# A change to a kernel

A Trainium2 kernel in raw Bass. Each change is traced through the code before it is run; then its result is given, and at the end why.

## The inputs

From the reference program:

~~~python
kernel_name = 'mk_rec_standalone_d1_rec_r8_8570af'
_drawn_inputs = setup_inputs
def setup_inputs(seed: int=0):
    np.random.seed(seed)
    _w = jnp.asarray
    def _rec_inputs():
        import jax
        import jax.numpy as jnp
        _rk = jax.random.key(seed)
        r_x = -0.000611745 + 1.00059 * jax.random.normal(jax.random.fold_in(_rk, 1), (512, 39, 32), jnp.float32)
        return r_x
    r_x = _rec_inputs()
    def _L0_rec_setup():
        import jax, jax.numpy as jnp
        import numpy as np
        LAYER_SIZE = [200, 200, 200]
        SPLIT_HALF = True
        key = jax.random.key(seed)
        ks = jax.random.split(key, 8)
        B, F0, D = (256, 39, 32)
        field_nums = [F0]
        for i, s in enumerate(LAYER_SIZE):
            field_nums.append(s // 2 if SPLIT_HALF and i != len(LAYER_SIZE) - 1 else s)
        inp = {'x': jax.random.normal(ks[0], (B, F0, D), dtype=jnp.float32)}
        for i, s in enumerate(LAYER_SIZE):
            fan_in = field_nums[i] * F0
            scale = float(np.sqrt(6.0 / (fan_in + s)))
            inp[f'W{i}'] = jax.random.uniform(ks[1 + i], (fan_in, s), dtype=jnp.float32, minval=-scale, maxval=scale)
            inp[f'b{i}'] = jnp.zeros((s,), dtype=jnp.float32)
        return inp
    _L0_rec_all = _L0_rec_setup()
    _L0_rec_in = {k: v for k, v in _L0_rec_all.items() if k in ('W0', 'W1', 'W2', 'b0', 'b1', 'b2')}
    del _L0_rec_all
    return {'r_x': r_x, 'L0_rec_W0': _L0_rec_in['W0'], 'L0_rec_W1': _L0_rec_in['W1'], 'L0_rec_W2': _L0_rec_in['W2'], 'L0_rec_b0': _L0_rec_in['b0'], 'L0_rec_b1': _L0_rec_in['b1'], 'L0_rec_b2': _L0_rec_in['b2']}
def setup_inputs(seed=0):
    import zlib
    import numpy as np
    out = dict(_drawn_inputs(seed))
    spreads = {'L0_rec_b0': (0.0, 0.1), 'L0_rec_b1': (0.0, 0.1), 'L0_rec_b2': (0.0, 0.1)}
    factors = {}
    for name, (base, spread) in spreads.items():
        noise = np.random.default_rng([zlib.crc32(name.encode()), seed]).standard_normal(out[name].shape)
        drawn = base * np.exp(spread * noise) if base else spread * noise
        out[name] = jnp.asarray(drawn.astype(out[name].dtype))
    for name, factor in factors.items():
        out[name] = (out[name] * factor).astype(out[name].dtype)
    return out
~~~

## The kernel

This version passes the check below. Parts that the changes do not touch are left out, as marked.

~~~python
from contextlib import ExitStack
import concourse.bass as bass
from concourse import mybir
F32 = mybir.dt.float32
F32R = mybir.dt.float32r
ALU = mybir.AluOpType
ACT = mybir.ActivationFunctionType
P = 128
B, F, D = 512, 39, 32
O = 200
HID = 100
T = P
TILES = B // P
UNITS = TILES * D
SHIFTS = 3
L0_ONES = SHIFTS * F
L0_ROWS = L0_ONES + 1
L0_PAIRS = (F + 1) // 2
L0_CHUNKS = -(-L0_PAIRS // SHIFTS)
XROWS = F + SHIFTS * L0_CHUNKS - 1
NEAR = 13
REST = F - NEAR
WRAP = 20
Q = 4
BLOCKS = 10
FIELDS = Q * BLOCKS
WRAP_BLOCKS = 5
X_BANKS = 3
X_PER_BANK = 4
X_STORES = 2 * Q
MAIN = 96
TAIL = HID - MAIN
CHUNKS = 31
GROUP = 8
GROUPS = 4
TAIL_M = 7
TAIL_CHUNKS = -(-F // TAIL_M)
TAIL_ROWS = TAIL_M * TAIL
ONES_ROW = MAIN + TAIL_ROWS
TAIL_AT = GROUP * (GROUPS - 1)
RING, HIGH_RING = 3, 4
PERIOD = 2 * GROUPS + 1
OUT_COLS = 4 * HID
PLACES = {0: (0, 1), 1: (1, 2), 2: (2, 4)}
HEAD, LOOP_END, LOOP = 5, D - 3, 4
def group_chunks(g):
    return min(GROUP, CHUNKS - GROUP * g)
def first(n):
    if isinstance(n, int):
        if n == 0:
            return 2
        return PERIOD * n - 2 - max(0, n - (UNITS - 2))
    return PERIOD * n - 2
def ended(n):
    return n + 3
def layers_ended(r, d):
    return (1, 2) if r == TILES - 1 and d >= D - 2 else (0, 2)
def cin_kernel(nc, r_x, W0, W1, W2, b0, b1, b2, out):
    x, w0 = r_x.tensor, W0.tensor
    xt = nc.dram_tensor("x_by_unit", [UNITS, XROWS, T], F32)
    w0c = nc.dram_tensor("w0_columns_again", [REST, REST + WRAP, O], F32)
    w0r = nc.dram_tensor("w0_rows_again", [REST + WRAP, REST, O], F32)
    xt_t, w0c_t, w0r_t = xt.ap().tensor, w0c.ap().tensor, w0r.ap().tensor
    with ExitStack() as ctx:
        def sb(name, shape, dt=F32):
            return ctx.enter_context(nc.sbuf_tensor(name, shape, dt))
        def banks(name, n):
            return ctx.enter_context(nc.psum_tensor(name, [P, n, 512], F32))
        def sem(name):
            return ctx.enter_context(nc.semaphore(name))
# ... lines 71 to 77 left out
        mixed = sb("mixed", [P, HID_END])
        hid = {2: mixed[:, HID2_AT:HID1_AT].rearrange("p (i g t) -> p i g t", i=2, t=T),
               1: mixed[:, HID1_AT:HID_END].rearrange("p (i g t) -> p i g t", i=2, t=T)}
        z = sb("z", [P, RING, GROUP * T])
        z_high = [sb(f"z_high{i}", [P, GROUP * T], F32R) for i in range(HIGH_RING)]
        z_low = [sb(f"z_low{i}", [P, GROUP * T], F32R) for i in range(RING)]
        s = sb("s", [P, 4, 2, P])
        half = sb("half", [P, 3, 2, HID])
        ident = s[:, 2, 0, :]
        direct = sb("direct", [P, 4, HID])
        acc = banks("acc", 3)
        turned = banks("turned", 1)
        x_turned = banks("x_turned", X_BANKS)
        x_in = sem("x_in")
        x_turned_in = sem("x_turned_in")
        xts_in = sem("xts_in")
# ... lines 94 to 97 left out
        XB_COUNT = [32, 32, 32, 32]
        pairs_w_in = sem("pairs_w_in")
        w_in = [sem(f"w_in{g}") for g in range(2 * GROUPS)]
        W_COUNT = [32] * (GROUPS - 1) + [16 * (2 + TAIL_M)]
# ... lines 102 to 108 left out
        w_high_done = sem("w_high_done")
        w_low_done = sem("w_low_done")
        product = sem("product")
        high = sem("high")
        low = sem("low")
        freed = sem("freed")
        half_in, half2_in = sem("half_in"), sem("half2_in")
        s_in, s2_in = sem("s_in"), sem("s2_in")
        tail_dup = sem("tail_dup")
        turned_in = sem("turned_in")
        hid_in = {l: sem(f"hid{l}_in") for l in (1, 2)}
        direct_in = sem("direct_in")
        o_out = [sem(f"o_out{l}") for l in range(3)]
        block = ctx.enter_context(nc.Block())
        def stage(l, g):
            home = xb[1][:, :, :].rearrange("p c t -> p (c t)") if (l, g // 2) == (1, 1) else mixed
            at, n = ((g + l - 1) % 2 if home is mixed else g % 2) * GROUP * O, group_chunks(g)
            return home[:, at:at + n * O].rearrange("p (c o) -> p c o", o=O)
        z_all = z[:, :, :].rearrange("p r e -> p (r e)")
        pair_w, pair_w2 = (z_all[:, i * L0_CHUNKS * O:(i + 1) * L0_CHUNKS * O].rearrange("p (c o) -> p c o", o=O) for i in range(2))
        def x_tile(r):
            return (xb[0][:, :, :].rearrange("p c t -> p (c t)") if r == 0 else mixed)[:, 0:FIELDS * D]
        def xts(r):
            return x_tile(r).rearrange("p (k t) -> p k t", t=T)
        def piece(l, g):
            return w_split[l][:, GROUP * g:GROUP * g + group_chunks(g), :]
# ... lines 135 to 152 left out
        def _(sp):
            def load_x(r):
                at = r * (P * F * D)
                tile = x_tile(r)
                sp.dma_start(tile[:, 0:F * D], bass.AP(x, at, [[F * D, P], [1, F * D]])).then_inc(x_in, 16)
                sp.dma_start(tile[:, F * D:FIELDS * D], bass.AP(x, at, [[F * D, P], [1, D]])).then_inc(x_in, 16)
            def store_x(r):
                sp.wait_ge(xts_in, X_BANKS * (r + 1))
                at = r * (D * XROWS * T)
                for q in range(Q):
                    part = xts(r)[D * q:D * (q + 1), :, :]
                    sp.dma_start(bass.AP(xt_t, at + q * T, [[XROWS * T, D], [Q * T, BLOCKS], [1, T]]), part).then_inc(xt_done, 16)
                    k = 1 if q == 0 else 0
                    sp.dma_start(bass.AP(xt_t, at + (F + Q * k + q) * T, [[XROWS * T, D], [Q * T, WRAP_BLOCKS - k], [1, T]]),
                                 part[:, k:WRAP_BLOCKS, :]).then_inc(xt_done, 16)
            def load_pairs(u):
                for k in range(SHIFTS):
                    at = slice(k * F, (k + 1) * F)
                    sp.dma_start(x_left[at, :], bass.AP(xt_t, u * (XROWS * T), [[T, F], [1, T]])).then_inc(pairs_in, 16)
                    sp.dma_start(x_right[at, :, :],
                                 bass.AP(xt_t, u * (XROWS * T) + k * T, [[T, F], [SHIFTS * T, L0_CHUNKS], [1, T]]))\
                      .then_inc(pairs_in, 16)
# ... lines 175 to 238 left out
            def send(l, r, n):
                a, b = PLACES[l]
                sp.wait_ge(direct_in, n + 2)
                sp.dma_start(bass.AP(out.tensor, r * (P * OUT_COLS) + a * HID, [[OUT_COLS, P], [1, (b - a) * HID]]),
                             direct[:, a:b, :].rearrange("p h o -> p (h o)")).then_inc(o_out[l], 16)
            def period(r, d, n):
                at = first(n)
                layer0 = layers_ended(r, d)[0] == 0
                at2 = at + GROUPS + (1 if layer0 else 0)
                if d == D - 1:
                    send(0, r, n - 1)
                if d == 1 and r > 0:
                    send(1, r - 1, n - 1)
                if d == 2 and r > 0:
                    send(2, r - 1, n - 1)
                if d == 2 and r < TILES - 1:
                    if r == 0:
                        sp.wait_ge(w_low_done, 1 + 2 * GROUPS)
                    load_x(r + 1)
                if not (r == TILES - 1 and d >= D - 3):
                    sp.wait_ge(product, at + GROUPS + 1)
                    load_pairs(n + 3)
                for g in range(GROUPS):
                    if not (r == TILES - 1 and d == D - 1):
                        sp.wait_ge(product, at2 + g + 1)
                        load_xb(n + 1, 1 - d % 2, g)
                if d == HEAD - 1 and r < TILES - 1:
                    store_x(r + 1)
                    sp.wait_ge(xt_done, 16 * X_STORES * (r + 2))
# ... lines 268 to 273 left out
                for d in range(LOOP_END, D):
                    period(r, d, r * D + d)
            send(1, TILES - 1, UNITS)
            send(2, TILES - 1, UNITS + 1)
            for l in range(3):
                sp.wait_ge(o_out[l], 16 * TILES)
        @block.gpsimd
        def _(pool):
            pool.sem_inc(freed, RING)
            nc.gpsimd.memset(ident, 0.0).then_inc(consts_step, 1)
            nc.gpsimd.memset(s[:, 0:2, 0, HID + TAIL_ROWS - TAIL:P], 1.0).then_inc(consts, 1)
            pool.wait_ge(consts_step, 1)
            nc.gpsimd.affine_select(out=ident, in_=ident, compare_op=ALU.not_equal, fill=1.0,
                                    base=0, pattern=[[-1, P]], channel_multiplier=1).then_inc(consts, 1)
        @block.vector
        def _(dve):
            def low_w(i, w, st):
                dve.wait_ge(w_high_done, i + 1)
                nc.vector.tensor_tensor(w[:, :, O:2 * O], st, w[:, :, 0:O].bitcast(F32), ALU.subtract).then_inc(w_low_done, 1)
            def low_piece(i, l, g):
                low_w(i, piece(l, g), stage(l, g))
            def stage_zeros(l):
                nc.vector.memset(stage(l, GROUPS - 1)[MAIN:P, :, :], 0.0).then_inc(stage_ready, 1)
            def ones(i):
                nc.vector.memset(xb[i][MAIN:P, TAIL_AT:CHUNKS, :], 1.0).then_inc(ones_set, 1)
            def slot_read(number):
                if not isinstance(number, int) or number >= RING:
                    dve.wait_ge(low, number - RING + 1)
            def product0(u, number, slot):
                slot_read(number)
                dve.wait_ge(pairs_in, 96 * (u + 1))
                left = x_left[0:L0_ROWS, :].unsqueeze(1).to_broadcast([L0_ROWS, L0_CHUNKS, T])
                dst = z[0:L0_ROWS, slot % RING, 0:L0_CHUNKS * T].rearrange("p (c t) -> p c t", t=T)
                nc.vector.tensor_tensor(dst, left, x_right[0:L0_ROWS, :, :], ALU.mult).then_inc(product, 1)
            def product12(layer, u, par, g, number, slot):
                slot_read(number)
                if g == 0:
                    dve.wait_ge(hid_in[layer], u + 1)
                if layer == 1:
                    dve.wait_ge(xb_in[g], XB_COUNT[g] * (u + 1))
                n = group_chunks(g)
                left = hid[layer][:, par, g, :].unsqueeze(1).to_broadcast([P, n, T])
                dst = z[:, slot % RING, 0:n * T].rearrange("p (c t) -> p c t", t=T)
                nc.vector.tensor_tensor(dst, left, xb[par][:, GROUP * g:GROUP * g + n, :], ALU.mult).then_inc(product, 1)
            def lows(number, slot, rows, n):
                dve.wait_ge(high, number + 1)
                dve.wait_ge(freed, number + 1)
                nc.vector.tensor_tensor(z_low[slot % RING][0:rows, 0:n * T], z[0:rows, slot % RING, 0:n * T],
                                        z_high[slot % HIGH_RING][0:rows, 0:n * T].bitcast(F32), ALU.subtract).then_inc(low, 1)
            def sums(a, b, step, added):
                dve.wait_ge(half_in, step)
                if added is not None:
                    dve.wait_ge(direct_in, added)
                nc.vector.tensor_tensor(s[:, a:b, :, 0:HID], acc[:, a:b, 0:O].rearrange("p l (h o) -> p l h o", o=HID),
                                        half[:, a:b, :, :], ALU.add).then_inc(s_in, 1)
            def sums2(u):
                dve.wait_ge(half2_in, u + 1)
                dve.wait_ge(direct_in, u + 3)
                nc.vector.tensor_tensor(s[:, 2:4, 1, 0:HID], acc[:, 2, 0:O].rearrange("p (h o) -> p h o", o=HID),
                                        half[:, 2, :, :], ALU.add).then_inc(s2_in, 1)
            def fresh(a, b):
                return nc.vector.tensor_scalar(direct[:, a:b, :], s[:, a:b, 1, 0:HID], 0.0, None, ALU.max)
            def add(a, b):
                return nc.vector.scalar_tensor_tensor(direct[:, a:b, :], s[:, a:b, 1, 0:HID], 0.0, direct[:, a:b, :], ALU.max, ALU.add)
            def directs(r, d, n):
                dve.wait_ge(s_in, ended(n - 1))
                dve.wait_ge(direct_in, n + 1)
                if not (r == 0 and d == 1):
                    dve.wait_ge(s2_in, n - 1)
                if d == D - 1:
                    if r < TILES - 1:
                        dve.wait_ge(o_out[0], 16 * (r + 1))
                        fresh(0, 1)
                    add(1, 4).then_inc(direct_in, 1)
                elif d == 1:
                    add(0, 1)
                    if r == 0:
                        fresh(1, 2).then_inc(direct_in, 1)
                    else:
                        dve.wait_ge(o_out[1], 16 * r)
                        fresh(1, 2)
                        add(2, 4).then_inc(direct_in, 1)
                elif d == 2:
                    add(0, 2)
                    if r > 0:
                        dve.wait_ge(o_out[2], 16 * r)
                    fresh(2, 4).then_inc(direct_in, 1)
                else:
                    add(0, 4).then_inc(direct_in, 1)
            nc.vector.memset(pair_w, 0.0).then_inc(cleared, 1)
            nc.vector.memset(pair_w2, 0.0).then_inc(cleared, 1)
            nc.vector.memset(x_left[MAIN:P, :], 1.0).then_inc(ones_l0, 1)
            nc.vector.memset(x_right[MAIN:P, :, :], 1.0).then_inc(ones_l0, 1)
            ones(0)
            stage_zeros(1)
# ... lines 369 to 371 left out
            low_w(0, w_split[0][0:L0_ROWS, :, :], pair_w[0:L0_ROWS, :, :])
            dve.wait_ge(w_low_done, 1)
            product0(0, 0, 0)
            lows(0, 0, L0_ROWS, L0_CHUNKS)
            low_piece(1, 1, 0)
            sums(0, 1, 1, None)
            low_piece(2, 1, 1)
            product0(1, 1, 1)
            at = first(0)
            product12(1, 0, 0, 0, at, at)
            lows(1, 1, L0_ROWS, L0_CHUNKS)
            dve.wait_ge(s_in, 1)
            fresh(0, 1).then_inc(direct_in, 1)
            product12(1, 0, 0, 1, at + 1, at + 1)
            lows(at, at, P, group_chunks(0))
            low_piece(3, 1, 2)
            sums(0, 1, 2, 1)
            product12(1, 0, 0, 2, at + 2, at + 2)
            lows(at + 1, at + 1, P, group_chunks(1))
            low_piece(4, 1, 3)
            dve.wait_ge(w_low_done, 5)
            ones(1)
            product12(1, 0, 0, 3, at + 3, at + 3)
            lows(at + 2, at + 2, P, group_chunks(2))
            dve.wait_ge(s_in, 2)
            dve.wait_ge(direct_in, 1)
            add(0, 1).then_inc(direct_in, 1)
# ... lines 399 to 401 left out
            low_piece(6, 2, 1)
            dve.wait_ge(w_low_done, 7)
            stage_zeros(2)
            def period(r, d, n, base, sl):
                par = d % 2
                second, final = (r, d) == (0, 1), (r, d) == (TILES - 1, D - 1)
                a, b = layers_ended(r, d)
                def slot(p):
                    return sl + p
                product12(1, n, par, 0, base, slot(0))
                if second:
                    lows(base - 1, slot(-1), L0_ROWS, L0_CHUNKS)
                else:
                    lows(base - 1, slot(-1), P, group_chunks(3))
                product12(1, n, par, 1, base + 1, slot(1))
                lows(base, slot(0), P, group_chunks(0))
                if second:
                    sums(0, 2, ended(0), 2)
                product12(1, n, par, 2, base + 2, slot(2))
                lows(base + 1, slot(1), P, group_chunks(1))
                product12(1, n, par, 3, base + 3, slot(3))
                if second:
                    low_piece(7, 2, 2)
                lows(base + 2, slot(2), P, group_chunks(2))
                if not second:
                    sums2(n - 2)
                directs(r, d, n)
                q = 4
                if a == 0:
                    product0(n + 2, base + 4, slot(4))
                    lows(base + 3, slot(3), P, group_chunks(3))
                    q = 5
                if second:
                    low_piece(8, 2, 3)
                product12(2, n - 1, 1 - par, 0, base + q, slot(q))
                if a == 0:
                    lows(base + 4, slot(4), L0_ROWS, L0_CHUNKS)
                else:
                    lows(base + 3, slot(3), P, group_chunks(3))
                product12(2, n - 1, 1 - par, 1, base + q + 1, slot(q + 1))
                lows(base + q, slot(q), P, group_chunks(0))
                product12(2, n - 1, 1 - par, 2, base + q + 2, slot(q + 2))
                lows(base + q + 1, slot(q + 1), P, group_chunks(1))
                if final:
                    sums(a, b, ended(n), n + 2)
                product12(2, n - 1, 1 - par, 3, base + q + 3, slot(q + 3))
                lows(base + q + 2, slot(q + 2), P, group_chunks(2))
                if not final:
                    sums(a, b, ended(n), n + 2)
            for r in range(TILES):
                for d in range(1 if r == 0 else 0, HEAD):
                    n = r * D + d
# ... lines 454 to 460 left out
            at = first(UNITS)
            lows(at - 1, at - 1, P, group_chunks(3))
            product12(2, UNITS - 1, 1, 0, at, at)
            sums2(UNITS - 2)
            for g in range(1, GROUPS):
                product12(2, UNITS - 1, 1, g, at + g, at + g)
                lows(at + g - 1, at + g - 1, P, group_chunks(g - 1))
            lows(at + 3, at + 3, P, group_chunks(3))
            dve.wait_ge(s_in, ended(UNITS - 1))
            dve.wait_ge(s2_in, UNITS - 1)
            dve.wait_ge(direct_in, UNITS + 1)
            add(1, 4).then_inc(direct_in, 1)
            sums2(UNITS - 1)
            dve.wait_ge(s2_in, UNITS)
            dve.wait_ge(direct_in, UNITS + 2)
            add(2, 4).then_inc(direct_in, 1)
        @block.scalar
        def _(act):
            def highs(number, slot, rows, n):
                act.wait_ge(freed, number + 1 - (HIGH_RING - RING))
                act.wait_ge(product, number + 1)
                nc.scalar.activation(z_high[slot % HIGH_RING][0:rows, 0:n * T], z[0:rows, slot % RING, 0:n * T], ACT.Copy).then_inc(high, 1)
            def second_half(a, b, last):
                act.wait_ge(freed, RING + last + 1)
                nc.scalar.activation(half[:, a:b, :, :], acc[:, a:b, O:2 * O].rearrange("p l (h o) -> p l h o", o=HID), ACT.Copy)\
                  .then_inc(half_in, 1)
            def second_half2(last):
                act.wait_ge(freed, RING + last + 1)
                nc.scalar.activation(half[:, 2, :, :], acc[:, 2, O:2 * O].rearrange("p (h o) -> p h o", o=HID), ACT.Copy)\
                  .then_inc(half2_in, 1)
            def dup(a, b, step):
                act.wait_ge(s_in, step)
                nc.scalar.activation(s[:, a:b, 0, HID:HID + TAIL_ROWS - TAIL].rearrange("p l (j q) -> p l j q", q=TAIL),
                                     s[:, a:b, 0, MAIN:HID].unsqueeze(2).to_broadcast([P, b - a, TAIL_M - 1, TAIL]), ACT.Copy).then_inc(tail_dup, 1)
            def hidden(l, u, par, step):
                h, t = hid[l + 1][:, par, :, :], turned[:, 0, l * P:(l + 1) * P]
                act.wait_ge(turned_in, step)
                nc.scalar.activation(h[0:MAIN, :, :], t[0:MAIN, :].unsqueeze(1).to_broadcast([MAIN, GROUPS, T]), ACT.Relu)
                nc.scalar.activation(h[MAIN:P, GROUPS - 1, :], t[MAIN:P, :], ACT.Relu)
                for g in range(GROUPS - 1):
                    last = nc.scalar.activation(h[MAIN:P, g, :], t[32 * g:32 * (g + 1), :], ACT.Relu)
                last.then_inc(hid_in[l + 1], 1)
            def turned_x(r, bank):
                n = min(X_PER_BANK, BLOCKS - X_PER_BANK * bank)
                act.wait_ge(x_turned_in, X_BANKS * (r + 1))
                nc.scalar.activation(xts(r)[:, X_PER_BANK * bank:X_PER_BANK * bank + n, :],
                                     x_turned[:, bank, 0:n * T].rearrange("p (k t) -> p k t", t=T), ACT.Copy).then_inc(xts_in, 1)
            def high_w(w, st):
                nc.scalar.activation(w[:, :, 0:O], st, ACT.Copy).then_inc(w_high_done, 1)
            def high_piece(l, g):
                act.wait_ge(w_in[GROUPS * (l - 1) + g], W_COUNT[g])
                high_w(piece(l, g), stage(l, g))
            for bank in range(X_BANKS):
                turned_x(0, bank)
            act.wait_ge(pair_sum, 1)
            high_w(w_split[0][0:L0_ROWS, :, :], pair_w[0:L0_ROWS, :, :])
            highs(0, 0, L0_ROWS, L0_CHUNKS)
            high_piece(1, 0)
            second_half(0, 1, 0)
            act.wait_ge(consts, 2)
            dup(0, 1, 1)
            high_piece(1, 1)
            hidden(0, 0, 0, 1)
            highs(1, 1, L0_ROWS, L0_CHUNKS)
            at = first(0)
            highs(at, at, P, group_chunks(0))
            high_piece(1, 2)
            second_half(0, 1, 1)
            dup(0, 1, 2)
            highs(at + 1, at + 1, P, group_chunks(1))
            high_piece(1, 3)
# ... lines 532 to 537 left out
            def period(r, d, n, base, sl):
                par = d % 2
                second, final = (r, d) == (0, 1), (r, d) == (TILES - 1, D - 1)
                turn = d == HEAD - 1 and r < TILES - 1
                a, b = layers_ended(r, d)
                def slot(p):
                    return sl + p
                highs(base, slot(0), P, group_chunks(0))
                if second:
                    second_half(0, 2, base - 1)
                highs(base + 1, slot(1), P, group_chunks(1))
                if second:
                    dup(0, 2, ended(0))
                highs(base + 2, slot(2), P, group_chunks(2))
                if second:
                    high_piece(2, 2)
                    act.wait_ge(w_low_done, 8)
                else:
                    second_half2(base - 1)
                hidden(1, n - 1, 1 - par, ended(n - 1))
                highs(base + 3, slot(3), P, group_chunks(3))
                q = 4
                if a == 0:
                    highs(base + 4, slot(4), L0_ROWS, L0_CHUNKS)
                    q = 5
                if not final:
                    hidden(0, n + 1, 1 - par, ended(n - 1))
                if second:
                    high_piece(2, 3)
                highs(base + q, slot(q), P, group_chunks(0))
                if turn:
                    for bank in range(X_BANKS):
                        turned_x(r + 1, bank)
                highs(base + q + 1, slot(q + 1), P, group_chunks(1))
                if final:
                    second_half(a, b, base + q - 1)
                highs(base + q + 2, slot(q + 2), P, group_chunks(2))
                if final:
                    dup(a, b, ended(n))
                else:
                    second_half(a, b, base + q - 1)
                highs(base + q + 3, slot(q + 3), P, group_chunks(3))
                if not final:
                    dup(a, b, ended(n))
            for r in range(TILES):
                for d in range(1 if r == 0 else 0, HEAD):
                    n = r * D + d
# ... lines 585 to 590 left out
                    period(r, d, n, first(n), first(n))
            at = first(UNITS)
            hidden(1, UNITS - 1, 1, ended(UNITS - 1))
            second_half2(at - 1)
            for g in range(GROUPS):
                highs(at + g, at + g, P, group_chunks(g))
            second_half2(at + 3)
        @block.tensor
        def _(pe):
            def multiply(layer, number, slot, g=0):
                c0, n = (0, L0_CHUNKS) if layer == 0 else (GROUP * g, group_chunks(g))
                rows, chunks = (L0_ROWS, L0_CHUNKS) if layer == 0 else (P, CHUNKS)
                a = acc[:, layer, :]
                pe.wait_ge(low, number + 1)
                for c in range(c0, c0 + n):
                    tok = slice((c - c0) * T, (c - c0 + 1) * T)
                    w = w_split[layer][0:rows, c, :]
                    nc.tensor.matmul(a[:, 0:2 * O], z_high[slot % HIGH_RING][0:rows, tok], w, start=(c == 0), stop=False, skip_group_check=True)
                    last = nc.tensor.matmul(a[:, 0:O], z_low[slot % RING][0:rows, tok], w[:, 0:O], start=False, stop=(c == chunks - 1),
                                            skip_group_check=True)
                last.then_inc(freed, 1)
            def transpose(a, b, step):
                pe.wait_ge(tail_dup, step)
                if a == 0 and not (isinstance(step, int) and step < 2):
                    pe.wait_ge(hid_in[1], step - 1)
                if b == 2 and not (isinstance(step, int) and step < 4):
                    pe.wait_ge(hid_in[2], step - 3)
                for l in range(a, b):
                    last = nc.tensor.transpose(turned[:, 0, l * P:(l + 1) * P], s[:, l, 0, :], ident)
                last.then_inc(turned_in, 1)
            def turn_x(r):
                pe.wait_ge(x_in, 32 * (r + 1))
                if r > 0:
                    pe.wait_ge(xts_in, X_BANKS * r)
                for k in range(BLOCKS):
                    bank, j = k // X_PER_BANK, k % X_PER_BANK
                    t = nc.tensor.transpose(x_turned[:, bank, j * T:(j + 1) * T], x_tile(r)[:, k * P:(k + 1) * P], ident)
                    if j == X_PER_BANK - 1 or k == BLOCKS - 1:
                        t.then_inc(x_turned_in, 1)
            pe.wait_ge(consts, 2)
            turn_x(0)
            pe.wait_ge(w_low_done, 1)
            multiply(0, 0, 0)
            transpose(0, 1, 1)
            pe.wait_ge(s_in, 1)
            multiply(0, 1, 1)
            at = first(0)
            for g in range(GROUPS):
                pe.wait_ge(w_low_done, 2 + g)
                multiply(1, at + g, at + g, g)
                if g == 0:
                    transpose(0, 1, 2)
            multiply(0, at + GROUPS, at + GROUPS)
            def period(r, d, n, base, sl):
                second, final = (r, d) == (0, 1), (r, d) == (TILES - 1, D - 1)
                a, b = layers_ended(r, d)
                def slot(p):
                    return sl + p
                pe.wait_ge(s_in, ended(n - 1))
                multiply(1, base, slot(0), 0)
                multiply(1, base + 1, slot(1), 1)
                if second:
                    transpose(0, 2, ended(0))
                if d == HEAD - 1 and r < TILES - 1:
                    turn_x(r + 1)
                multiply(1, base + 2, slot(2), 2)
                multiply(1, base + 3, slot(3), 3)
                q = 4
                if a == 0:
                    multiply(0, base + 4, slot(4))
                    q = 5
                if not second:
                    pe.wait_ge(s2_in, n - 1)
                for g in range(GROUPS):
                    if second:
                        pe.wait_ge(w_low_done, 2 + GROUPS + g)
                    if final and g == GROUPS - 1:
                        transpose(a, b, ended(n))
                    multiply(2, base + q + g, slot(q + g), g)
                if not final:
                    transpose(a, b, ended(n))
            for r in range(TILES):
                for d in range(1 if r == 0 else 0, HEAD):
                    n = r * D + d
# ... lines 675 to 679 left out
                    n = r * D + d
                    period(r, d, n, first(n), first(n))
            at = first(UNITS)
            pe.wait_ge(s2_in, UNITS - 1)
            for g in range(GROUPS):
                multiply(2, at + g, at + g, g)
_INS = ["r_x", "L0_rec_W0", "L0_rec_W1", "L0_rec_W2", "L0_rec_b0", "L0_rec_b1", "L0_rec_b2"]
_OUTS = [((B, OUT_COLS), "float32")]
def kernel(**inputs):
    import numpy as _np
    import concourse.bacc as _bacc
    from concourse import mybir as _mybir
    from concourse.bass_utils import run_bass_kernel_spmd as _run
    nc = _bacc.Bacc("TRN2", target_bir_lowering=False, num_devices=1)
    arrays, args = {}, []
    for name in _INS:
        a = _np.ascontiguousarray(inputs[name])
        arrays[f"in_{name}_dram"] = a
        args.append(nc.dram_tensor(f"in_{name}_dram", a.shape, _mybir.dt.from_np(a.dtype), kind="ExternalInput").ap())
    for i, (shape, dtype) in enumerate(_OUTS):
        dt = _mybir.dt.from_np(_np.dtype(dtype))
        args.append(nc.dram_tensor(f"out_{i}_dram", shape, dt, kind="ExternalOutput").ap())
    cin_kernel(nc, *args)
    r = _run(nc, [arrays], core_ids=[0])
    return r.results[0]["out_0_dram"]
~~~

## The check

Each version is built for the chip and then run in the instruction-level simulator with its race detector on. The run must end, and the outputs must be finite and agree with the reference within bounds. A version can fail by a data race, a semaphore race, a deadlock, NaN or inf, wrong values, a read of memory that it has not written, or a refusal by the build. The simulator fills memory that was never written with NaN and refuses most reads of bytes that still belong to an earlier tile.

## Change 1, to the kernel above

~~~diff
--- before.py
+++ after.py
@@ -25,7 +25,7 @@
 BLOCKS = 10
 FIELDS = Q * BLOCKS
 WRAP_BLOCKS = 5
-X_BANKS = 3
+X_PARTS = 3
 X_PER_BANK = 4
 X_STORES = 2 * Q
 MAIN = 96
@@ -54,7 +54,11 @@
 def ended(n):
     return n + 3
 def layers_ended(r, d):
-    return (1, 2) if r == TILES - 1 and d >= D - 2 else (0, 2)
+    if (r, d) == (0, 0):
+        return 0, 2
+    if r == TILES - 1 and d >= D - 2:
+        return 1, (2 if d == D - 1 else 3)
+    return 0, 3
 def cin_kernel(nc, r_x, W0, W1, W2, b0, b1, b2, out):
     x, w0 = r_x.tensor, W0.tensor
     xt = nc.dram_tensor("x_by_unit", [UNITS, XROWS, T], F32)
@@ -81,13 +85,16 @@
         z = sb("z", [P, RING, GROUP * T])
         z_high = [sb(f"z_high{i}", [P, GROUP * T], F32R) for i in range(HIGH_RING)]
         z_low = [sb(f"z_low{i}", [P, GROUP * T], F32R) for i in range(RING)]
-        s = sb("s", [P, 4, 2, P])
+        s = sb("s", [P, 3, 2, P])
         half = sb("half", [P, 3, 2, HID])
-        ident = s[:, 2, 0, :]
+        ident = sb("ident", [P, P])[:, :]
         direct = sb("direct", [P, 4, HID])
-        acc = banks("acc", 3)
+        both = banks("acc", 6)
+        acc = [both[:, 0:3, :], both[:, 3:6, :]]
         turned = banks("turned", 1)
-        x_turned = banks("x_turned", X_BANKS)
+        x_turned = banks("x_turned", 1)
+        def x_part(r, part):
+            return acc[1][:, part, :] if r == 0 else x_turned[:, 0, :]
         x_in = sem("x_in")
         x_turned_in = sem("x_turned_in")
         xts_in = sem("xts_in")
@@ -112,8 +119,8 @@
         high = sem("high")
         low = sem("low")
         freed = sem("freed")
-        half_in, half2_in = sem("half_in"), sem("half2_in")
-        s_in, s2_in = sem("s_in"), sem("s2_in")
+        half_in = sem("half_in")
+        s_in = sem("s_in")
         tail_dup = sem("tail_dup")
         turned_in = sem("turned_in")
         hid_in = {l: sem(f"hid{l}_in") for l in (1, 2)}
@@ -157,7 +164,7 @@
                 sp.dma_start(tile[:, 0:F * D], bass.AP(x, at, [[F * D, P], [1, F * D]])).then_inc(x_in, 16)
                 sp.dma_start(tile[:, F * D:FIELDS * D], bass.AP(x, at, [[F * D, P], [1, D]])).then_inc(x_in, 16)
             def store_x(r):
-                sp.wait_ge(xts_in, X_BANKS * (r + 1))
+                sp.wait_ge(xts_in, X_PARTS * (r + 1))
                 at = r * (D * XROWS * T)
                 for q in range(Q):
                     part = xts(r)[D * q:D * (q + 1), :, :]
@@ -274,7 +281,7 @@
                 for d in range(LOOP_END, D):
                     period(r, d, r * D + d)
             send(1, TILES - 1, UNITS)
-            send(2, TILES - 1, UNITS + 1)
+            send(2, TILES - 1, UNITS + 2)
             for l in range(3):
                 sp.wait_ge(o_out[l], 16 * TILES)
         @block.gpsimd
@@ -320,31 +327,30 @@
                 dve.wait_ge(freed, number + 1)
                 nc.vector.tensor_tensor(z_low[slot % RING][0:rows, 0:n * T], z[0:rows, slot % RING, 0:n * T],
                                         z_high[slot % HIGH_RING][0:rows, 0:n * T].bitcast(F32), ALU.subtract).then_inc(low, 1)
-            def sums(a, b, step, added):
+            def sums(a, b, par, step, added):
                 dve.wait_ge(half_in, step)
                 if added is not None:
                     dve.wait_ge(direct_in, added)
-                nc.vector.tensor_tensor(s[:, a:b, :, 0:HID], acc[:, a:b, 0:O].rearrange("p l (h o) -> p l h o", o=HID),
+                nc.vector.tensor_tensor(s[:, a:b, :, 0:HID],
+                                        acc[par][:, a:b, 0:O].rearrange("p l (h o) -> p l h o", o=HID),
                                         half[:, a:b, :, :], ALU.add).then_inc(s_in, 1)
-            def sums2(u):
-                dve.wait_ge(half2_in, u + 1)
-                dve.wait_ge(direct_in, u + 3)
-                nc.vector.tensor_tensor(s[:, 2:4, 1, 0:HID], acc[:, 2, 0:O].rearrange("p (h o) -> p h o", o=HID),
-                                        half[:, 2, :, :], ALU.add).then_inc(s2_in, 1)
+            def places(a, b):
+                return direct[:, a:b, :], (s[:, a:b, 1, 0:HID] if b <= 2 else s[:, 2, :, 0:HID])
             def fresh(a, b):
-                return nc.vector.tensor_scalar(direct[:, a:b, :], s[:, a:b, 1, 0:HID], 0.0, None, ALU.max)
+                to, new = places(a, b)
+                return nc.vector.tensor_scalar(to, new, 0.0, None, ALU.max)
             def add(a, b):
-                return nc.vector.scalar_tensor_tensor(direct[:, a:b, :], s[:, a:b, 1, 0:HID], 0.0, direct[:, a:b, :], ALU.max, ALU.add)
+                to, new = places(a, b)
+                return nc.vector.scalar_tensor_tensor(to, new, 0.0, to, ALU.max, ALU.add)
             def directs(r, d, n):
                 dve.wait_ge(s_in, ended(n - 1))
                 dve.wait_ge(direct_in, n + 1)
-                if not (r == 0 and d == 1):
-                    dve.wait_ge(s2_in, n - 1)
                 if d == D - 1:
                     if r < TILES - 1:
                         dve.wait_ge(o_out[0], 16 * (r + 1))
                         fresh(0, 1)
-                    add(1, 4).then_inc(direct_in, 1)
+                    add(1, 2)
+                    add(2, 4).then_inc(direct_in, 1)
                 elif d == 1:
                     add(0, 1)
                     if r == 0:
@@ -359,7 +365,8 @@
                         dve.wait_ge(o_out[2], 16 * r)
                     fresh(2, 4).then_inc(direct_in, 1)
                 else:
-                    add(0, 4).then_inc(direct_in, 1)
+                    add(0, 2)
+                    add(2, 4).then_inc(direct_in, 1)
             nc.vector.memset(pair_w, 0.0).then_inc(cleared, 1)
             nc.vector.memset(pair_w2, 0.0).then_inc(cleared, 1)
             nc.vector.memset(x_left[MAIN:P, :], 1.0).then_inc(ones_l0, 1)
@@ -374,7 +381,7 @@
             product0(0, 0, 0)
             lows(0, 0, L0_ROWS, L0_CHUNKS)
             low_piece(1, 1, 0)
-            sums(0, 1, 1, None)
+            sums(0, 1, 0, 1, None)
             low_piece(2, 1, 1)
             product0(1, 1, 1)
             at = first(0)
@@ -385,7 +392,7 @@
             product12(1, 0, 0, 1, at + 1, at + 1)
             lows(at, at, P, group_chunks(0))
             low_piece(3, 1, 2)
-            sums(0, 1, 2, 1)
+            sums(0, 1, 1, 2, 1)
             product12(1, 0, 0, 2, at + 2, at + 2)
             lows(at + 1, at + 1, P, group_chunks(1))
             low_piece(4, 1, 3)
@@ -406,6 +413,7 @@
                 par = d % 2
                 second, final = (r, d) == (0, 1), (r, d) == (TILES - 1, D - 1)
                 a, b = layers_ended(r, d)
+                last_a, last_b = layers_ended(*((r, d - 1) if d else (r - 1, D - 1)))
                 def slot(p):
                     return sl + p
                 product12(1, n, par, 0, base, slot(0))
@@ -415,20 +423,18 @@
                     lows(base - 1, slot(-1), P, group_chunks(3))
                 product12(1, n, par, 1, base + 1, slot(1))
                 lows(base, slot(0), P, group_chunks(0))
-                if second:
-                    sums(0, 2, ended(0), 2)
                 product12(1, n, par, 2, base + 2, slot(2))
+                sums(last_a, last_b, 1 - par, ended(n - 1), n + 1)
                 lows(base + 1, slot(1), P, group_chunks(1))
                 product12(1, n, par, 3, base + 3, slot(3))
                 if second:
                     low_piece(7, 2, 2)
                 lows(base + 2, slot(2), P, group_chunks(2))
-                if not second:
-                    sums2(n - 2)
-                directs(r, d, n)
                 q = 4
                 if a == 0:
                     product0(n + 2, base + 4, slot(4))
+                directs(r, d, n)
+                if a == 0:
                     lows(base + 3, slot(3), P, group_chunks(3))
                     q = 5
                 if second:
@@ -443,11 +449,9 @@
                 product12(2, n - 1, 1 - par, 2, base + q + 2, slot(q + 2))
                 lows(base + q + 1, slot(q + 1), P, group_chunks(1))
                 if final:
-                    sums(a, b, ended(n), n + 2)
+                    sums(a, b, par, ended(n), n + 2)
                 product12(2, n - 1, 1 - par, 3, base + q + 3, slot(q + 3))
                 lows(base + q + 2, slot(q + 2), P, group_chunks(2))
-                if not final:
-                    sums(a, b, ended(n), n + 2)
             for r in range(TILES):
                 for d in range(1 if r == 0 else 0, HEAD):
                     n = r * D + d
@@ -461,18 +465,21 @@
             at = first(UNITS)
             lows(at - 1, at - 1, P, group_chunks(3))
             product12(2, UNITS - 1, 1, 0, at, at)
-            sums2(UNITS - 2)
+            dve.wait_ge(s_in, UNITS + 2)
+            dve.wait_ge(direct_in, UNITS + 1)
+            add(1, 2).then_inc(direct_in, 1)
             for g in range(1, GROUPS):
                 product12(2, UNITS - 1, 1, g, at + g, at + g)
+                if g == 1:
+                    sums(2, 3, 1, UNITS + 3, None)
                 lows(at + g - 1, at + g - 1, P, group_chunks(g - 1))
             lows(at + 3, at + 3, P, group_chunks(3))
-            dve.wait_ge(s_in, ended(UNITS - 1))
-            dve.wait_ge(s2_in, UNITS - 1)
-            dve.wait_ge(direct_in, UNITS + 1)
-            add(1, 4).then_inc(direct_in, 1)
-            sums2(UNITS - 1)
-            dve.wait_ge(s2_in, UNITS)
+            dve.wait_ge(s_in, UNITS + 3)
             dve.wait_ge(direct_in, UNITS + 2)
+            add(2, 4).then_inc(direct_in, 1)
+            sums(2, 3, 0, UNITS + 4, UNITS + 3)
+            dve.wait_ge(s_in, UNITS + 4)
+            dve.wait_ge(direct_in, UNITS + 3)
             add(2, 4).then_inc(direct_in, 1)
         @block.scalar
         def _(act):
@@ -480,14 +487,10 @@
                 act.wait_ge(freed, number + 1 - (HIGH_RING - RING))
                 act.wait_ge(product, number + 1)
                 nc.scalar.activation(z_high[slot % HIGH_RING][0:rows, 0:n * T], z[0:rows, slot % RING, 0:n * T], ACT.Copy).then_inc(high, 1)
-            def second_half(a, b, last):
+            def second_half(a, b, par, last):
                 act.wait_ge(freed, RING + last + 1)
-                nc.scalar.activation(half[:, a:b, :, :], acc[:, a:b, O:2 * O].rearrange("p l (h o) -> p l h o", o=HID), ACT.Copy)\
+                nc.scalar.activation(half[:, a:b, :, :], acc[par][:, a:b, O:2 * O].rearrange("p l (h o) -> p l h o", o=HID), ACT.Copy)\
                   .then_inc(half_in, 1)
-            def second_half2(last):
-                act.wait_ge(freed, RING + last + 1)
-                nc.scalar.activation(half[:, 2, :, :], acc[:, 2, O:2 * O].rearrange("p (h o) -> p h o", o=HID), ACT.Copy)\
-                  .then_inc(half2_in, 1)
             def dup(a, b, step):
                 act.wait_ge(s_in, step)
                 nc.scalar.activation(s[:, a:b, 0, HID:HID + TAIL_ROWS - TAIL].rearrange("p l (j q) -> p l j q", q=TAIL),
@@ -500,23 +503,23 @@
                 for g in range(GROUPS - 1):
                     last = nc.scalar.activation(h[MAIN:P, g, :], t[32 * g:32 * (g + 1), :], ACT.Relu)
                 last.then_inc(hid_in[l + 1], 1)
-            def turned_x(r, bank):
-                n = min(X_PER_BANK, BLOCKS - X_PER_BANK * bank)
-                act.wait_ge(x_turned_in, X_BANKS * (r + 1))
-                nc.scalar.activation(xts(r)[:, X_PER_BANK * bank:X_PER_BANK * bank + n, :],
-                                     x_turned[:, bank, 0:n * T].rearrange("p (k t) -> p k t", t=T), ACT.Copy).then_inc(xts_in, 1)
+            def turned_x(r, part):
+                n = min(X_PER_BANK, BLOCKS - X_PER_BANK * part)
+                act.wait_ge(x_turned_in, X_PARTS * r + part + 1)
+                nc.scalar.activation(xts(r)[:, X_PER_BANK * part:X_PER_BANK * part + n, :],
+                                     x_part(r, part)[:, 0:n * T].rearrange("p (k t) -> p k t", t=T), ACT.Copy).then_inc(xts_in, 1)
             def high_w(w, st):
                 nc.scalar.activation(w[:, :, 0:O], st, ACT.Copy).then_inc(w_high_done, 1)
             def high_piece(l, g):
                 act.wait_ge(w_in[GROUPS * (l - 1) + g], W_COUNT[g])
                 high_w(piece(l, g), stage(l, g))
-            for bank in range(X_BANKS):
-                turned_x(0, bank)
+            for part in range(X_PARTS):
+                turned_x(0, part)
             act.wait_ge(pair_sum, 1)
             high_w(w_split[0][0:L0_ROWS, :, :], pair_w[0:L0_ROWS, :, :])
             highs(0, 0, L0_ROWS, L0_CHUNKS)
             high_piece(1, 0)
-            second_half(0, 1, 0)
+            second_half(0, 1, 0, 0)
             act.wait_ge(consts, 2)
             dup(0, 1, 1)
             high_piece(1, 1)
@@ -525,7 +528,7 @@
             at = first(0)
             highs(at, at, P, group_chunks(0))
             high_piece(1, 2)
-            second_half(0, 1, 1)
+            second_half(0, 1, 1, 1)
             dup(0, 1, 2)
             highs(at + 1, at + 1, P, group_chunks(1))
             high_piece(1, 3)
@@ -540,45 +543,44 @@
                 second, final = (r, d) == (0, 1), (r, d) == (TILES - 1, D - 1)
                 turn = d == HEAD - 1 and r < TILES - 1
                 a, b = layers_ended(r, d)
+                last_a, last_b = layers_ended(*((r, d - 1) if d else (r - 1, D - 1)))
                 def slot(p):
                     return sl + p
                 highs(base, slot(0), P, group_chunks(0))
-                if second:
-                    second_half(0, 2, base - 1)
                 highs(base + 1, slot(1), P, group_chunks(1))
-                if second:
-                    dup(0, 2, ended(0))
+                second_half(last_a, last_b, 1 - par, base - 1)
                 highs(base + 2, slot(2), P, group_chunks(2))
+                if last_b > 2:
+                    dup(last_a, 2, ended(n - 1))
+                else:
+                    dup(0, 2, ended(n - 1))
                 if second:
                     high_piece(2, 2)
                     act.wait_ge(w_low_done, 8)
-                else:
-                    second_half2(base - 1)
                 hidden(1, n - 1, 1 - par, ended(n - 1))
                 highs(base + 3, slot(3), P, group_chunks(3))
                 q = 4
                 if a == 0:
                     highs(base + 4, slot(4), L0_ROWS, L0_CHUNKS)
                     q = 5
-                if not final:
+                if last_a == 0:
                     hidden(0, n + 1, 1 - par, ended(n - 1))
+                if turn:
+                    turned_x(r + 1, 0)
                 if second:
                     high_piece(2, 3)
                 highs(base + q, slot(q), P, group_chunks(0))
+                highs(base + q + 1, slot(q + 1), P, group_chunks(1))
                 if turn:
-                    for bank in range(X_BANKS):
-                        turned_x(r + 1, bank)
-                highs(base + q + 1, slot(q + 1), P, group_chunks(1))
+                    turned_x(r + 1, 1)
                 if final:
-                    second_half(a, b, base + q - 1)
+                    second_half(a, b, par, base + q - 1)
                 highs(base + q + 2, slot(q + 2), P, group_chunks(2))
                 if final:
                     dup(a, b, ended(n))
-                else:
-                    second_half(a, b, base + q - 1)
                 highs(base + q + 3, slot(q + 3), P, group_chunks(3))
-                if not final:
-                    dup(a, b, ended(n))
+                if turn:
+                    turned_x(r + 1, 2)
             for r in range(TILES):
                 for d in range(1 if r == 0 else 0, HEAD):
                     n = r * D + d
@@ -591,16 +593,16 @@
                     period(r, d, n, first(n), first(n))
             at = first(UNITS)
             hidden(1, UNITS - 1, 1, ended(UNITS - 1))
-            second_half2(at - 1)
+            second_half(2, 3, 1, at - 1)
             for g in range(GROUPS):
                 highs(at + g, at + g, P, group_chunks(g))
-            second_half2(at + 3)
+            second_half(2, 3, 0, at + 3)
         @block.tensor
         def _(pe):
-            def multiply(layer, number, slot, g=0):
+            def multiply(layer, par, number, slot, g=0):
                 c0, n = (0, L0_CHUNKS) if layer == 0 else (GROUP * g, group_chunks(g))
                 rows, chunks = (L0_ROWS, L0_CHUNKS) if layer == 0 else (P, CHUNKS)
-                a = acc[:, layer, :]
+                a = acc[par][:, layer, :]
                 pe.wait_ge(low, number + 1)
                 for c in range(c0, c0 + n):
                     tok = slice((c - c0) * T, (c - c0 + 1) * T)
@@ -618,57 +620,60 @@
                 for l in range(a, b):
                     last = nc.tensor.transpose(turned[:, 0, l * P:(l + 1) * P], s[:, l, 0, :], ident)
                 last.then_inc(turned_in, 1)
-            def turn_x(r):
+            def turn_x(r, part):
                 pe.wait_ge(x_in, 32 * (r + 1))
                 if r > 0:
-                    pe.wait_ge(xts_in, X_BANKS * r)
-                for k in range(BLOCKS):
-                    bank, j = k // X_PER_BANK, k % X_PER_BANK
-                    t = nc.tensor.transpose(x_turned[:, bank, j * T:(j + 1) * T], x_tile(r)[:, k * P:(k + 1) * P], ident)
-                    if j == X_PER_BANK - 1 or k == BLOCKS - 1:
-                        t.then_inc(x_turned_in, 1)
+                    pe.wait_ge(xts_in, X_PARTS * r + part)
+                for k in range(X_PER_BANK * part, min(BLOCKS, X_PER_BANK * (part + 1))):
+                    j = k % X_PER_BANK
+                    last = nc.tensor.transpose(x_part(r, part)[:, j * T:(j + 1) * T], x_tile(r)[:, k * P:(k + 1) * P], ident)
+                last.then_inc(x_turned_in, 1)
             pe.wait_ge(consts, 2)
-            turn_x(0)
+            for part in range(X_PARTS):
+                turn_x(0, part)
             pe.wait_ge(w_low_done, 1)
-            multiply(0, 0, 0)
+            multiply(0, 0, 0, 0)
             transpose(0, 1, 1)
+            pe.wait_ge(xts_in, X_PARTS)
+            multiply(0, 1, 1, 1)
             pe.wait_ge(s_in, 1)
-            multiply(0, 1, 1)
             at = first(0)
             for g in range(GROUPS):
                 pe.wait_ge(w_low_done, 2 + g)
-                multiply(1, at + g, at + g, g)
+                multiply(1, 0, at + g, at + g, g)
                 if g == 0:
                     transpose(0, 1, 2)
-            multiply(0, at + GROUPS, at + GROUPS)
+            multiply(0, 0, at + GROUPS, at + GROUPS)
             def period(r, d, n, base, sl):
                 second, final = (r, d) == (0, 1), (r, d) == (TILES - 1, D - 1)
+                par = d % 2
+                turn = d == HEAD - 1 and r < TILES - 1
                 a, b = layers_ended(r, d)
+                last_a, last_b = layers_ended(*((r, d - 1) if d else (r - 1, D - 1)))
                 def slot(p):
                     return sl + p
-                pe.wait_ge(s_in, ended(n - 1))
-                multiply(1, base, slot(0), 0)
-                multiply(1, base + 1, slot(1), 1)
-                if second:
-                    transpose(0, 2, ended(0))
-                if d == HEAD - 1 and r < TILES - 1:
-                    turn_x(r + 1)
-                multiply(1, base + 2, slot(2), 2)
-                multiply(1, base + 3, slot(3), 3)
+                pe.wait_ge(s_in, ended(n - 2))
+                multiply(1, par, base, slot(0), 0)
+                transpose(last_a, 2, ended(n - 1))
+                multiply(1, par, base + 1, slot(1), 1)
+                if turn:
+                    turn_x(r + 1, 0)
+                multiply(1, par, base + 2, slot(2), 2)
+                multiply(1, par, base + 3, slot(3), 3)
+                if turn:
+                    turn_x(r + 1, 1)
                 q = 4
                 if a == 0:
-                    multiply(0, base + 4, slot(4))
+                    multiply(0, par, base + 4, slot(4))
                     q = 5
-                if not second:
-                    pe.wait_ge(s2_in, n - 1)
                 for g in range(GROUPS):
                     if second:
                         pe.wait_ge(w_low_done, 2 + GROUPS + g)
                     if final and g == GROUPS - 1:
                         transpose(a, b, ended(n))
-                    multiply(2, base + q + g, slot(q + g), g)
-                if not final:
-                    transpose(a, b, ended(n))
+                    multiply(2, par, base + q + g, slot(q + g), g)
+                    if turn and g == 0:
+                        turn_x(r + 1, 2)
             for r in range(TILES):
                 for d in range(1 if r == 0 else 0, HEAD):
                     n = r * D + d
@@ -680,9 +685,9 @@
                     n = r * D + d
                     period(r, d, n, first(n), first(n))
             at = first(UNITS)
-            pe.wait_ge(s2_in, UNITS - 1)
+            pe.wait_ge(s_in, UNITS + 1)
             for g in range(GROUPS):
-                multiply(2, at + g, at + g, g)
+                multiply(2, 0, at + g, at + g, g)
 _INS = ["r_x", "L0_rec_W0", "L0_rec_W1", "L0_rec_W2", "L0_rec_b0", "L0_rec_b1", "L0_rec_b2"]
 _OUTS = [((B, OUT_COLS), "float32")]
 def kernel(**inputs):
~~~

### Trace

1. Hunks in order.
 - `X_BANKS` becomes `X_PARTS`, and `layers_ended` now returns ranges that reach 3.
 - `s` has 3 layers and `ident` gets its own buffer. PSUM becomes `acc` 6 banks (two sets of 3), `turned` 1, `x_turned` 1. `x_part` lends acc[1] for r=0.
 - `half2_in` and `s2_in` go. `store_x` is renamed inside, and the last `send` waits one count later.
 - DVE: `sums` takes a parity, `places` is new, `sums2` goes, and `sums` moves into the next period. `directs` follows `product0`, and the tail is rewritten.
 - ACT: `second_half` and `dup` move a period later, and `turned_x` is split into parts.
 - PE: `multiply` takes a parity, the transpose moves after the first layer-1 multiply, and `turn_x` is split.

2. Space. `s` falls by 1024 bytes per partition and `ident` adds 512. PSUM is 6+1+1 = 8 banks of 2 KiB, the full 16 KiB. It fits.

3. Is `ident` filled before use? GpSimd does memset, waits `consts_step`, then affine_select; with the memset of `s[:, 0:2, 0, 124:128]`, `consts` reaches 2. PE waits for 2 first. Closed.

4. Start-up banks. `turn_x(0, part)` writes acc[1] banks 0, 1, 2, and ACT copies each after `x_turned_in` 1, 2, 3. The first accumulation into acc[1] is `multiply(0, 1, 1, 1)`, behind `pe.wait_ge(xts_in, X_PARTS)` = 3. Copies go in place: part 0 writes columns 0:512, which PE has read, while PE reads 512:1024. Acc[0] layer 0 is rewritten by number 6 after `s_in` 1. No overlap.

5. Start-up counts. `sums(0,1,0,1,None)` gives `s_in` 1 from acc[0]; `sums(0,1,1,2,1)` gives 2 from acc[1], matched by `second_half(0,1,1,1)`. Period n then raises `half_in`, `s_in` and `tail_dup` to n+2. `direct_in` is 2 before period 1 and n+2 after period n. The waits `ended(n-1)` = n+2 and `n + 1` agree.

6. Can PE overwrite a bank still being read? Period n writes acc[n%2] after `s_in >= ended(n-2)` = n+1. That count comes from the sum issued in period n-1, which reads acc of period n-2, the same parity. The ACT read precedes it through `half_in`. n=1: count 2, acc[1] layer 0 read. n=2: count 3. n=127: count 128. Up to period 126, ACT and DVE otherwise read the opposite parity, in different banks.

7. Are `half` and `s` safe to overwrite? ACT writes `half` in period n after its `dup` of period n-1 waited for `s_in` n+1, so the earlier sum has read it. The sum of period n writes `s` after `half_in` n+2, which needs `freed >= RING + base`; multiply base-1 follows the previous transpose on PE, and the Trainium skill says matmuls complete in program order. The old DVE reads are behind `direct_in` n+1. Both buffers are covered.

8. Cycle with the moved transpose? PE stops after multiply base for `tail_dup` n+2. ACT's `dup` follows `highs(base+2)`, which needs product base+3 counts and `freed` base+2, that is base-1 finished multiplies. DVE's sum follows `product12` base+2, whose slot wait is its own low count base. `half_in` needs multiply base-1, fed by `lows(base-1)`, DVE's second item. Then `lows(base+2)` needs `freed` base+3, that is base multiplies, already finished. No cycle.

9. Period 1 specially: last is (0,2), so acc[0] layers 0 and 1 are summed, units 2 and 0. `high_piece(2,2)` follows `dup`; `low_piece(7,2,2)` follows product 10, after `lows(8)`. `hidden(1,0)` still waits for `w_low_done` 8. Progress holds.

10. `turned` bank: step n+2 waits `hid_in[1]` n+1 and `hid_in[2]` n-1. At period 127 `last_a` is 1, so the first wait is absent; could ACT still read layer 0 for `hidden(0, 127)`? `tail_dup` 129 is raised by a dup issued after that read on ACT, a strict FIFO engine. Closed.

11. Which units reach `direct`? The period-n sum holds layer 0 unit n+1, layer 1 unit n-1, layer 2 unit n-2. d=1 resets place 1 and, for r > 0, adds places 2:4; d=2 resets 2:4; d=31 resets 0 for r < TILES - 1. `places(2,4)` reads `s[:, 2, :, 0:HID]`, shape [P,2,100], equal to `direct[:, 2:4, :]`. No call crosses a=1, b=4 any longer. The unmarked earlier `add` or `fresh` precedes an incremented one on the same in-order queue and touches other places.

12. Operands. `sums` over (0,3) is [P,3,2,100] with one PSUM input; only the count of the outer dimension grows. Legal. Acc[1] layer 2 is written in period 1, before period 2 reads it.

13. Turn, d=4. Part 0 waits `xts_in` 3(r+1). Part 1, after multiply base+3, waits for ACT's first copy. That copy comes after `highs(base+4)`, which needs base+2 finished multiplies (at most) and product0, independent of multiply base+4. Part 2, after multiply base+5, waits for the second copy, behind `highs(base+6)`; that needs product base+6, whose slot wait is `lows(base+3)`. All are available. ACT's third copy waits for part 2, which PE can issue by then. `store_x` waits 3(r+2), the full total. No cycle, and the single bank alternates through `xts_in`.

14. Symbolic loop. The loop lines are left out; `d % 2` already selects Python lists in ACT and DVE code, and `layers_ended` already compared d. A middle trip with d=12 gives (0,3) for both ranges. `first` advances 36 over four periods, so slots keep their residue mod 3 and mod 4.

15. End. n=126: range (1,3), last (0,3), so unit 127 layer 0 is summed, and `last_a == 0` gives an issued hidden(0,127). n=127: sum (1,3) from acc[0], `s_in` 129; then (1,2) from acc[1] at `half_in` 130, after multiplies base to base+3. PE is then in layer 2's bank. Transpose step 130 waits `hid_in[2]` 127, which `hidden(1,126)` gives.

16. Tail. `s_in` 130 and `direct_in` 129 precede `add(1,2)`, giving 130, met by `send(1)`. Sum from acc[1] layer 2 needs `half_in` 131, giving `s_in` 131; `add(2,4)` gives 131. PE writes acc[0] layer 2 after `s_in` 129. Does ACT's second tail copy overwrite `half` while that sum reads it? It waits for multiply at+3, which needs `lows(at+3)`, later than the sum in DVE's FIFO. The last sum gives 132, the last add 132, and `send(2, ..., UNITS + 2)` is UNITS + 4 = 132. Totals agree.

17. Omitted loading lines might name a removed constant; they are not guessed at. No fault was found. The riskiest new access is period n's multiply into acc[n%2], closed by `pe.wait_ge(s_in, ended(n - 2))`; next is the loan of acc[1], closed by `xts_in` 3. The forecast is a pass.

Verdict before the run: it passes the check (chance of passing: 86 in 100).

### Result

The version passed the check. It also gave the right result on a Trainium2 chip.

## Why change 1 passed

A near version failed with a data race:

~~~text
RaceCondition: Single-core race (core 0)
WRITE(mixed) without proper synchronization with prior op READ(mixed) which is DVE instruction #42, but this WRITE is only synchronized with DVE instructions through #39.
Prior Instruction I-1969 : DVE TensorTensor wait:S[w_high_done]>=8 out=[dt.float32r@w_split2_set+6600:[[12400, 128], [400, 8], [1, 200]]] in=[dt.float32@mixed_set+1600:[[4224, 128], [1, 1600]], dt.float32@w_split2_set+6400:[[12400, 128], [400, 8], [1, 200]]] op=AluOpType.subtract  update:S[w_low_done]++1
[cut]
~~~

From that version to this one:

~~~diff
--- before.py
+++ after.py
@@ -557,4 +557,5 @@
                 if second:
                     high_piece(2, 2)
+                    act.wait_ge(w_low_done, 8)
                 hidden(1, n - 1, 1 - par, ended(n - 1))
                 highs(base + 3, slot(3), P, group_chunks(3))
@@ -568,5 +569,4 @@
                     turned_x(r + 1, 0)
                 if second:
-                    act.wait_ge(w_low_done, 8)
                     high_piece(2, 3)
                 highs(base + q, slot(q), P, group_chunks(0))
~~~

The easiest place to break is ACT's period 1, `(r, d) == (0, 1)`. There `hidden(1, n - 1, ...)` writes `hid[2]`, which lies in `mixed`. The message gives `mixed` rows of 4224 elements. With `hid[2]` and `hid[1]` each 2·4·128 = 1024 elements, and `hid[1]` ending the row, `hid[2]` covers 2176:3200 (inferred, since the offset constants are not printed).

`stage(2, 2)` starts at ((2 + 2 - 1) % 2)·1600 = 1600 and covers 1600:3200, so the two overlap. DVE reads this stage in `low_piece(7, 2, 2)`, whose subtract raises `w_low_done` to 8. `act.wait_ge(w_low_done, 8)` before `hidden` orders the write after that read.

The near version put the wait after `hidden`, just before `high_piece(2, 3)`. Its message names the prior read: wait `w_high_done` >= 8, `mixed_set+1600`, 1600 elements, which is this subtract. The writer's instruction is cut, but among the ACT instructions that the move leaves without the wait, only the activations of `hidden(1, n - 1, ...)` write columns of `mixed` inside 1600:3200: `hidden(0, n + 1, ...)` writes `hid[1]`, from 3200 on.

The rule comes from the message and the code: a write on one engine must be ordered after the other engine's last read of the same bytes, here by a wait for that read's semaphore. The new bank pairs hold by `pe.wait_ge(s_in, ended(n - 2))`, whose count n+1 includes the previous sum of that parity.

The trace in hindsight. The forecast was right. Steps 6 and 8 decide it for the new order: count n+1 protects the reused accumulator set, and the moved transpose closes no cycle. Recounted, the counts hold. One detail of step 14 is false: in the printed ACT code `d % 2` only indexes the access patterns of `hid`, and the list it already selected is DVE's `xb[par]`. The conclusion of that step does not change.

Step 9 names the wait that matters in the near version, "still waits for `w_low_done` 8", but treats it as progress only. It does not connect `hid[2]` with the stage bytes that DVE still reads in `mixed`. The ranking in step 17 leaves that overlap out.

Step 17 leaves the unseen loading lines open; the run settles that doubt, and those of the turn in step 13 and the tail in step 16, for this version.

To carry over. When work is reordered around a one-time wait on a staging buffer, map which later tensors share its bytes and check that the wait on the other engine's last read stands before the first write to any of them, not just before the next staging step.
